# Building the first expert tile's rows on TensorE from on-chip data instead of an indirect gather

A Trainium2 kernel in raw Bass, reviewed for correctness before it was run.

## The reference

~~~python
import numpy as np
import jax
import jax.numpy as jnp
def _softmax(x, axis=-1):
    return jax.nn.softmax(x, axis=axis)
def _gelu(x):
    return jax.nn.gelu(x, approximate=True)
def _silu(x):
    return jax.nn.silu(x)
def _sigmoid(x):
    return jax.nn.sigmoid(x)
def _layernorm(x, axis=-1, eps=1e-05):
    m = jnp.mean(x, axis=axis, keepdims=True)
    v = jnp.var(x, axis=axis, keepdims=True)
    return (x - m) / jnp.sqrt(v + eps)
def _scatter_add(tgt, idx, src, axis=0):
    return tgt.at[idx].add(src)
def _segment_sum(src, seg, n):
    return jax.ops.segment_sum(src, seg, n)
kernel_name = 'mk_audio_tower_d1_tok_audfeat2048_r4_778e33'
def setup_inputs(seed: int=0):
    np.random.seed(seed)
    _w = jnp.asarray
    def _rec_inputs():
        import jax
        import jax.numpy as jnp
        _rk = jax.random.key(seed)
        x = -0.000392918 + 0.999932 * jax.random.normal(jax.random.fold_in(_rk, 1), (64, 125, 64), jnp.float32)
        return x
    x = _rec_inputs()
    def _L0_tok_setup():
        import jax, jax.numpy as jnp
        import numpy as np
        TIN = 16
        FEAT = 64
        IN_DIM = TIN * FEAT
        HDIM = 512
        EPS = 1e-06
        def layer_norm(x, gamma, beta, eps):
            mu = jnp.mean(x, axis=-1, keepdims=True)
            var = jnp.mean(jnp.square(x - mu), axis=-1, keepdims=True)
            return (x - mu) * jax.lax.rsqrt(var + eps) * gamma + beta
        key = jax.random.key(seed)
        ks = jax.random.split(key, 4)
        x = jax.random.normal(ks[0], (64, 1024, FEAT), dtype=jnp.float32)
        W = jax.random.normal(ks[1], (IN_DIM, HDIM), dtype=jnp.float32) / np.sqrt(IN_DIM)
        b = jnp.zeros((HDIM,), dtype=jnp.float32)
        g1 = jnp.ones((IN_DIM,), dtype=jnp.float32)
        b1 = jnp.zeros((IN_DIM,), dtype=jnp.float32)
        g2 = jnp.ones((HDIM,), dtype=jnp.float32)
        b2 = jnp.zeros((HDIM,), dtype=jnp.float32)
        return {'x': x, 'W': W, 'b': b, 'g1': g1, 'b1': b1, 'g2': g2, 'b2': b2}
    _L0_tok_all = _L0_tok_setup()
    _L0_tok_in = {k: v for k, v in _L0_tok_all.items() if k in ('W', 'b', 'g1', 'b1', 'g2', 'b2')}
    del _L0_tok_all
    def _L0_attn_setup():
        import jax, jax.numpy as jnp
        import numpy as np
        EPS_NORM = 1e-06
        EPS_Q = 1e-05
        def rmsnorm(x, g):
            var = jnp.mean(jnp.square(x), axis=-1, keepdims=True)
            return x * jax.lax.rsqrt(var + EPS_NORM) * g
        def act_quant(x):
            scale = 127.0 / jnp.clip(jnp.max(jnp.abs(x), axis=-1, keepdims=True), EPS_Q, None)
            return jnp.clip(jnp.round(x * scale), -128.0, 127.0) / scale
        def weight_quant(w):
            scale = 1.0 / jnp.clip(jnp.mean(jnp.abs(w)), EPS_Q, None)
            return jnp.clip(jnp.round(w * scale), -1.0, 1.0) / scale
        def ste(x, fn):
            return x + jax.lax.stop_gradient(fn(x) - x)
        def bitlinear(x, w, g):
            xn = rmsnorm(x, g)
            xq = ste(xn, act_quant)
            wq = ste(w, weight_quant)
            return jnp.einsum('bsd,od->bso', xq, wq)
        key = jax.random.key(seed)
        k1, k2, k3 = jax.random.split(key, 3)
        B, S, D, I = (4, 1024, 512, 1408)
        x = jax.random.normal(k1, (B, S, D), dtype=jnp.float32)
        w_gate = jax.random.normal(k2, (2 * I, D), dtype=jnp.float32) * D ** (-0.5)
        g_gate = jnp.ones((D,), dtype=jnp.float32)
        w_down = jax.random.normal(k3, (D, I), dtype=jnp.float32) * I ** (-0.5)
        g_down = jnp.ones((I,), dtype=jnp.float32)
        return {'x': x, 'w_gate': w_gate, 'g_gate': g_gate, 'w_down': w_down, 'g_down': g_down}
    _L0_attn_all = _L0_attn_setup()
    _L0_attn_in = {k: v for k, v in _L0_attn_all.items() if k in ('w_gate', 'g_gate', 'w_down', 'g_down')}
    del _L0_attn_all
    def _L0_ffn_setup():
        import jax, jax.numpy as jnp
        import numpy as np
        B, S, H, E, K, I = (2, 256, 512, 32, 8, 192)
        key = jax.random.key(seed)
        ks = jax.random.split(key, 5)
        scaled = lambda k, shp, fan: jax.random.normal(k, shp, jnp.float32) * fan ** (-0.5)
        return {'hidden_states': jax.random.normal(ks[0], (B, S, H), jnp.float32), 'router_w': scaled(ks[1], (E, H), H), 'w_gate': scaled(ks[2], (E, H, I), H), 'w_up': scaled(ks[3], (E, H, I), H), 'w_down': scaled(ks[4], (E, I, H), I)}
    _L0_ffn_all = _L0_ffn_setup()
    _L0_ffn_in = {k: v for k, v in _L0_ffn_all.items() if k in ('router_w', 'w_gate', 'w_up', 'w_down')}
    del _L0_ffn_all
    return {'x': x, 'L0_tok_W': _L0_tok_in['W'], 'L0_tok_b': _L0_tok_in['b'], 'L0_tok_g1': _L0_tok_in['g1'], 'L0_tok_b1': _L0_tok_in['b1'], 'L0_tok_g2': _L0_tok_in['g2'], 'L0_tok_b2': _L0_tok_in['b2'], 'L0_attn_w_gate': _L0_attn_in['w_gate'], 'L0_attn_g_gate': _L0_attn_in['g_gate'], 'L0_attn_w_down': _L0_attn_in['w_down'], 'L0_attn_g_down': _L0_attn_in['g_down'], 'L0_ffn_router_w': _L0_ffn_in['router_w'], 'L0_ffn_w_gate': _L0_ffn_in['w_gate'], 'L0_ffn_w_up': _L0_ffn_in['w_up'], 'L0_ffn_w_down': _L0_ffn_in['w_down']}
def reference(x, L0_tok_W, L0_tok_b, L0_tok_g1, L0_tok_b1, L0_tok_g2, L0_tok_b2, L0_attn_w_gate, L0_attn_g_gate, L0_attn_w_down, L0_attn_g_down, L0_ffn_router_w, L0_ffn_w_gate, L0_ffn_w_up, L0_ffn_w_down):
    import jax
    import jax.numpy as jnp
    def _L0_tok_ref(x, W, b, g1, b1, g2, b2):
        import jax, jax.numpy as jnp
        import numpy as np
        TIN = 16
        FEAT = 64
        IN_DIM = TIN * FEAT
        HDIM = 512
        EPS = 1e-06
        def layer_norm(x, gamma, beta, eps):
            mu = jnp.mean(x, axis=-1, keepdims=True)
            var = jnp.mean(jnp.square(x - mu), axis=-1, keepdims=True)
            return (x - mu) * jax.lax.rsqrt(var + eps) * gamma + beta
        bsz, T, F = x.shape
        n_patch = T // TIN
        x = x[:, :n_patch * TIN, :].reshape(bsz, n_patch, TIN * F)
        x = layer_norm(x, g1, b1, EPS)
        x = jnp.einsum('bpd,dh->bph', x, W) + b
        return layer_norm(x, g2, b2, EPS)
    def _L0_attn_ref(x, w_gate, g_gate, w_down, g_down):
        import jax, jax.numpy as jnp
        import numpy as np
        EPS_NORM = 1e-06
        EPS_Q = 1e-05
        def rmsnorm(x, g):
            var = jnp.mean(jnp.square(x), axis=-1, keepdims=True)
            return x * jax.lax.rsqrt(var + EPS_NORM) * g
        def act_quant(x):
            scale = 127.0 / jnp.clip(jnp.max(jnp.abs(x), axis=-1, keepdims=True), EPS_Q, None)
            return jnp.clip(jnp.round(x * scale), -128.0, 127.0) / scale
        def weight_quant(w):
            scale = 1.0 / jnp.clip(jnp.mean(jnp.abs(w)), EPS_Q, None)
            return jnp.clip(jnp.round(w * scale), -1.0, 1.0) / scale
        def ste(x, fn):
            return x + jax.lax.stop_gradient(fn(x) - x)
        def bitlinear(x, w, g):
            xn = rmsnorm(x, g)
            xq = ste(xn, act_quant)
            wq = ste(w, weight_quant)
            return jnp.einsum('bsd,od->bso', xq, wq)
        y = bitlinear(x, w_gate, g_gate)
        gate, v = jnp.split(y, 2, axis=-1)
        swiglu_out = gate * jax.nn.sigmoid(gate) * v
        z = bitlinear(swiglu_out, w_down, g_down)
        return z
    def _L0_ffn_ref(hidden_states, router_w, w_gate, w_up, w_down):
        import jax, jax.numpy as jnp
        import numpy as np
        B, S, H, E, K, I = (2, 256, 512, 32, 8, 192)
        Bq, Sq, Hd = hidden_states.shape
        x = hidden_states.reshape(-1, Hd)
        logits = x @ router_w.T
        probs = jax.nn.softmax(logits.astype(jnp.float32), axis=-1)
        rw, sel = jax.lax.top_k(probs, K)
        rw = rw / jnp.sum(rw, axis=-1, keepdims=True)
        rw = rw.astype(x.dtype)
        def body(acc, operand):
            e, wg, wu, wd = operand
            w_e = jnp.sum(jnp.where(sel == e, rw, jnp.zeros_like(rw)), axis=-1)
            h = jax.nn.silu(x @ wg) * (x @ wu)
            return (acc + h @ wd * w_e[:, None], None)
        acc0 = jnp.zeros_like(x)
        acc, _ = jax.lax.scan(body, acc0, (jnp.arange(E), w_gate, w_up, w_down))
        return acc.reshape(Bq, Sq, Hd)
    h = _L0_tok_ref(x, L0_tok_W, L0_tok_b, L0_tok_g1, L0_tok_b1, L0_tok_g2, L0_tok_b2)
    h = h + _L0_attn_ref(_layernorm(h, axis=-1), L0_attn_w_gate, L0_attn_g_gate, L0_attn_w_down, L0_attn_g_down)
    h = h + _L0_ffn_ref(_layernorm(h, axis=-1), L0_ffn_router_w, L0_ffn_w_gate, L0_ffn_w_up, L0_ffn_w_down)
    return h
_drawn_inputs = setup_inputs
def setup_inputs(seed=0):
    import zlib
    import numpy as np
    out = dict(_drawn_inputs(seed))
    spreads = {'L0_tok_b': (0.0, 0.1),
     'L0_tok_g1': (1.0, 0.2),
     'L0_tok_b1': (0.0, 0.1),
     'L0_tok_g2': (1.0, 0.2),
     'L0_tok_b2': (0.0, 0.1),
     'L0_attn_g_gate': (1.0, 0.2),
     'L0_attn_g_down': (1.0, 0.2)}
    factors = {}
    for name, (base, spread) in spreads.items():
        noise = np.random.default_rng([zlib.crc32(name.encode()), seed]).standard_normal(out[name].shape)
        drawn = base * np.exp(spread * noise) if base else spread * noise
        out[name] = jnp.asarray(drawn.astype(out[name].dtype))
    for name, factor in factors.items():
        out[name] = (out[name] * factor).astype(out[name].dtype)
    return out
~~~

## The kernel before

This version passed the check below.

Parts that the change does not touch are left out, as marked.

~~~python
import concourse.bass as bass
from concourse import mybir
from contextlib import ExitStack
F32 = mybir.dt.float32
F32R = mybir.dt.float32r
BF16 = mybir.dt.bfloat16
F16 = mybir.dt.float16
I32 = mybir.dt.int32
ALU = mybir.AluOpType
ACT = mybir.ActivationFunctionType
AX = mybir.AxisListType
NB, NPATCH, TIN, FEAT = 64, 7, 16, 64
TOK = NB * NPATCH
NG, G = 4, TOK // 4
KIN = TIN * FEAT
KC = KIN // 128
D = 512
DC = D // 128
I1 = 1408
IC = I1 // 128
NE, TOPK, IE = 32, 8, 192
P = 128
LIST = 32
LEAD = 4
FAR = 6
NL = 96
ROW = D + NE
ROWS = P + TOK
IB = IE - P
WG = 2 * 4 * IE
WCOLS = WG + 2 * D
MAGIC = 1.5 * 2.0 ** 23
QUANT_MAGIC = MAGIC + 0x3E00
R = 12
NLIST = 8
EPS6, EPS5 = 1e-6, 1e-5
UNPICKED = 1024.0
N_ROOTS = 6 * NG
# ... lines 39 to 46 left out
    eng.wait_ge(sem, value)
class Tile:
    def __init__(self, t):
        self.t, self.slot, self.two, self.four, self.eight = t, t % R, t % 2, t % 4, t % 8
    def upto(self, d=0):
        return self.t + d + 1
    def loaded(self):
        return 16 * (self.t // R + 1)
    def gathered(self):
        return 16 * (self.t // 8 + 1)
    def added(self):
        return 16 * (self.t // 2 + 1)
class Quad:
    def __init__(self, k, i):
        self.k, self.i, self.two, self.eight = k, i, i, i
    def upto(self, d=0):
        return 2 * self.k + (NE + self.i + d + 1)
    def first_list(self):
        return NLIST * self.k + 4 * self.i
    def lists(self, u):
        return R * self.k + (NE + 4 * self.i + u + 1)
    def slot_of(self, u):
        return (NE + 4 * self.i + u) % R
    def loaded(self, u):
        return 16 * self.k + 16 * ((NE + 4 * self.i + u) // R + 1)
    def rest_loaded(self):
        return 16 * self.k + 16
    def gathered(self):
        return 16 * self.k + 16 * (NE // 8 + 1)
def pairs_of(eng, pairs_i, table_ready):
    eng.wait_ge(table_ready, 2)
    n_pairs = eng.value_load(pairs_i[0:1, 0:1], min_val=1, max_val=11)
    with eng.Fori(0, n_pairs) as k:
        yield k, n_pairs
def program(nc, x, w_tok, vecs, gb1, w_in, w_down, g_down, w_router, ffn, out):
    rows_dram = nc.dram_tensor("token_rows", (ROWS, ROW), F32).ap()
    acc_dram = [nc.dram_tensor(f"sum{n}", (ROWS, D), F32).ap() for n in range(2)]
    ctx = ExitStack()
    with ctx:
        def sb(name, shape, dt):
            return ctx.enter_context(nc.sbuf_tensor(name, shape, dt))
        def sem(name):
            return ctx.enter_context(nc.semaphore(name))
# ... lines 90 to 99 left out
        _, g2_bc, b2_bc, gin_bc = [early(D)[0:G, :] for _ in range(4)]
        gdn_bc = early(I1)[0:G, :]
        junk = early(3 * D // 2).bitcast(BF16)
        at[0] = 0
        rows = early(NG * ROW)[0:G, :].rearrange("p (g r) -> p g r", g=NG)
        early(4 * ROW)
        got = scrap[:, 0:8 * ROW].rearrange("p (s r) -> p s r", s=8)
        early(TOK)
        y_list = early(2 * D).rearrange("p (s d) -> p s d", s=2)
        swg = big[0:G, 22 * D - 2 * I1:22 * D].rearrange("p (s i) -> p s i", s=2)
        w_t = sb("w_t", [128, DC * 2 * I1], BF16)
        w_t4 = w_t[:, :].rearrange("p (c o) -> p c o", c=DC)
        w_t32 = w_t[:, :].bitcast(F32)
        spare = [0]
        def after(cols):
            spare[0] += cols
            assert spare[0] <= DC * I1
            return w_t32[:, spare[0] - cols:spare[0]]
        xr_t = after(2 * DC * G).rearrange("p (s c t) -> p s c t", s=2, c=DC)
# ... lines 119 to 192 left out
        t_a = sb("t_a", [NE, NL], F32)
        t_b = sb("t_b", [NE, NL], F32)
        owner = sb("owner", [NE, NL], F16)
        shift = sb("shift", [NE, NL], F16)
        owner_row = sb("owner_row", [1, NL], I32)
        pairs_f = sb("pairs_f", [1, 1], F32)
        pairs_i = sb("pairs_i", [1, 1], I32)
        token = sb("token", [128, TOK], F16)
        no_row = sb("no_row", [128, 1], F32)
        iota_p2 = sb("iota_p2", [128, 1], F32)
        sought = sb("sought", [128, NL // 4], F32)
        gate_w = sb("gate_w", [128, 2], F32)
        pick = sb("pick", [NE, 2, 128], F16)
        owns = sb("owns", [128, 2, NE], F32)
        gate_junk = sb("gate_junk", [128, 2, NE], F32)
        hit = sb("hit", [128, TOK], F16)
        idx_f = sb("idx_f", [128, 8], F32)
        idx = sb("idx", [128, 8], I32)
        add_idx = sb("add_idx", [128, 8], I32)
        warm_out = sb("warm_out", [1, 4], F32)
        ps = ctx.enter_context(nc.psum_tensor("ps", [128, 8, 512], F32))
# ... lines 214 to 220 left out
        HALF = I1 // 2
        POOL_COLS = 5 * 128
# ... lines 223 to 226 left out
        def low_half(t):
            return t.bitcast(F16)[:, 0::2]
        def got_at(s):
            return (s + 4) % 8
        def patch_bank(g, c):
# ... lines 232 to 296 left out
        xrt_ready = sem("xrt_ready")
        logit_done = sem("logit_done")
        logit_read = sem("logit_read")
        max_ready = sem("max_ready")
        exp_ready = sem("exp_ready")
        gate_ready = sem("gate_ready")
        rows_out = sem("rows_out")
        sums_ready = sem("sums_ready")
        gather_go = sem("gather_go")
        scatter_go = sem("scatter_go")
        mask_ready = sem("mask_ready")
        rank_done = sem("rank_done")
        count_done = sem("count_done")
        sum_ready = sem("sum_ready")
        count_ready = sem("count_ready")
        place_ready = sem("place_ready")
        over_ready = sem("over_ready")
        start_done = sem("start_done")
        owner_ready = sem("owner_ready")
# ... lines 316 to 342 left out
        ABS_COLS = (slice(0, 8), slice(8, 8 + DC))
        ABS_PART = [0, 3, 6, 9, 11, 14, 17, 20, 22]
        WIN_PART = [0, 6, 11, 17, 22]
        DOWN_PART = [0, 3, 6, 9, 11]
# ... lines 347 to 355 left out
        def _(sp):
# ... lines 357 to 376 left out
            sp.dma_start(rw_t[:, :, :], w_router.rearrange("p (c e) -> p c e", c=DC)).then_inc(ld_late, 16)
            sp.wait_ge(consts, 1)
            sp.dma_start(rows_dram[TOK:ROWS, :], zeros[:, :]).then_inc(rows_out, 16)
            for n in range(2):
                sp.dma_start(acc_dram[n][TOK:ROWS, :], zeros[:, 0:D]).then_inc(sums_ready, 16)
            for n in range(2):
                for g in range(NG):
                    sp.dma_start(acc_dram[n][g * G:(g + 1) * G, :], zeros[0:G, 0:D]).then_inc(sums_ready, 16)
            def load_expert(t):
                n, cols = t % R, WCOLS if t % 2 == 0 else WG + D
                sp.dma_start(slots[n][:, 0:cols], ffn[t, :, 0:cols]).then_inc(ld_gu[n], 16)
# ... lines 388 to 399 left out
            sp.wait_ge(swg_rest_ready, 1)
            sp.wait_ge(ssq2_ready, NG)
            load_expert(7)
            load_expert(8)
            sp.wait_ge(q2t_done, NG + 1)
            load_expert(9)
            for g in range(NG):
                sp.wait_ge(row_ready, g + 1)
                sp.dma_start(rows_v[:, g, 0:D], rows[:, g, 0:D]).then_inc(rows_out, 16)
            sp.wait_ge(gate_ready, NG)
            sp.dma_start(rows_v[:, :, D:ROW], rows[:, :, D:ROW]).then_inc(rows_out, 16)
            sp.wait_ge(z_done, NG)
            load_expert(10)
            sp.wait_ge(xt_done, 1)
            load_expert(11)
            for t in range(R, NE):
                sp.wait_ge(y_done, t - R + (1 if t % 2 else 2))
                load_expert(t)
            for k, n_pairs in pairs_of(sp, pairs_i, table_ready):
                for n in range(NLIST):
                    s = (NE + n) % R
                    e = sp.value_load(owner_row[0:1, bass.ds(NLIST * k + n, 1)], min_val=0, max_val=NE - 1)
# ... lines 422 to 432 left out
        def _(pool):
            chain = [0]
            def link(ins):
                chain[0] += 1
                ins.then_inc(pool_chain, 1)
                pool.wait_ge(pool_chain, chain[0])
            link(nc.gpsimd.memset(ones[:, :], 1.0))
            link(nc.gpsimd.memset(ident[:, :], 0.0))
# ... lines 441 to 452 left out
            nc.gpsimd.memset(unshift[:, :], -1536.0)
            nc.gpsimd.memset(zeros[:, :], 0.0).then_inc(consts, 1)
            roots = [0]
            def root(count=1):
                for _ in range(count):
                    n = roots[0]
                    roots[0] += 1
                    pool.wait_ge(root_ready, n + 1)
                    nc.gpsimd.tensor_tensor(root_out[:, n:n + 1], root_in[:, n:n + 1], minus_half[:, :], ALU.pow
                                            ).then_inc(root_done, 1)
            def down_gain(g):
                if g == 0:
                    pool.wait_ge(ld_late, 32)
                pool.wait_ge(swi_ready, g + 1)
                if g >= 2:
                    pool.wait_ge(q2t_done, g - 1)
                for a, b in ((0, HALF), (HALF, I1)) if g < NG - 1 else ((0, POOL_COLS),):
                    nc.gpsimd.tensor_tensor(swg[:, g % 2, a:b], swi[:, g % 2, a:b], gdn_bc[:, a:b], ALU.mult
                                            ).then_inc(swg_ready, 1)
                    yield
            def order_masks():
                link(nc.gpsimd.memset(before[:, :, :], 2.0))
                yield
                nc.gpsimd.affine_select(out=before[:, :, :], in_=before[:, :, :], compare_op=ALU.is_gt, fill=0.0,
                                        base=0, pattern=[[-G, NG], [1, TOK]], channel_multiplier=-1).then_inc(consts, 1)
                yield
            def routing_consts():
                link(nc.gpsimd.memset(before_e[:, :], 1.0))
                nc.gpsimd.affine_select(out=before_e[:, :], in_=before_e[:, :], compare_op=ALU.is_gt, fill=0.0,
                                        base=0, pattern=[[1, NE]], channel_multiplier=-1).then_inc(consts, 1)
                nc.gpsimd.memset(ones16[:, :], 1.0).then_inc(consts, 1)
                nc.gpsimd.memset(far16[:, :], UNPICKED).then_inc(consts, 1)
                for t, pattern, base, mult in ((iota_e, [[0, 1]], 0, 1), (iota_e16, [[0, 1]], 0, 1), (iota_t, [[1, NL]], 0, 0),
                                               (token, [[1, NG], [NG, G]], -TOK, -1),
                                               (no_row, [[0, 1]], TOK, 1), (iota_p2, [[0, 1]], 0, 2)):
                    nc.gpsimd.iota(t[:, :], pattern=pattern, base=base, channel_multiplier=mult,
                                   allow_small_or_imprecise_dtypes=True).then_inc(consts, 1)
            def levels_down(m):
                if m == 0:
                    pool.wait_ge(tot_read, 2)
                w = w_down_raw[:, DOWN_PART[m]:DOWN_PART[m + 1], :]
                nc.gpsimd.tensor_scalar(w, w, wscale[:, 1:2], MAGIC, ALU.mult, ALU.add).then_inc(pool_level_ready, 1)
            masks = order_masks()
            gains = [down_gain(g) for g in range(NG)]
# ... lines 497 to 512 left out
            root()
            next(gains[1])
            root()
            next(gains[2])
            next(gains[2])
            root()
            next(gains[3])
            root(1 + NG)
            nc.gpsimd.memset(place[:, :], 0.0).then_inc(consts, 1)
            def gather(m):
                s = m.eight
                pool.wait_ge(idx_ready, m.upto())
                if isinstance(m, Quad) and not isinstance(m.k, int):
                    pool.wait_ge(hid_ready, m.upto(-2))
                else:
                    wait(pool, hid_ready, m.upto(-8))
                pool.sem_inc(gather_go, 1)
                rows_ = bass.IndirectOffsetOnAxis(ap=idx[:, s:s + 1], axis=0)
                if isinstance(m, Tile) and m.t < 8:
                    nc.gpsimd.indirect_dma_start(got[:, got_at(s), :], None, rows_dram[:, :], rows_).then_inc(ld_got[s], 16)
                else:
                    nc.gpsimd.indirect_dma_start(got[:, got_at(s), :], None, rows_dram[:, :], rows_, bounds_check=TOK - 1,
                                                 oob_is_err=False).then_inc(ld_got[s], 16)
            def scatter(m):
                if m.t == NE - 1:
                    pool.wait_ge(y_last, 1)
                else:
                    pool.wait_ge(y_ready, m.upto())
                pool.wait_ge(add_ready, m.upto())
                if m.t >= 2:
                    pool.wait_ge(added[m.two], m.added() - 16)
                pool.sem_inc(scatter_go, 1)
                nc.gpsimd.indirect_dma_start(acc_dram[m.two][:, :],
                                             bass.IndirectOffsetOnAxis(ap=add_idx[:, m.eight:m.eight + 1], axis=0),
                                             y[:, m.four, :], None, compute_op=ALU.add).then_inc(added[m.two], 16)
            pool.wait_ge(rows_out, 16 * (NG + 2))
            for t in range(LEAD):
                gather(Tile(t))
            pool.wait_ge(sums_ready, 16 * 2 * (NG + 1))
            for t in range(NE):
                for m in (sought_early(t), sought_in(t)):
                    if m:
                        gather(m)
                if t % 2 and t >= 3:
                    scatter(Tile(t - 3))
                    scatter(Tile(t - 2))
            scatter(Tile(NE - 2))
            scatter(Tile(NE - 1))
            for k, n_pairs in pairs_of(pool, pairs_i, table_ready):
                for i in range(2):
                    gather(Quad(k + 1, i))
            for g in range(NG):
                for n in range(2):
                    pool.wait_ge(ld_part[n][g], 16)
                nc.gpsimd.tensor_tensor(part[0][:, g, :], part[0][:, g, :], part[1][:, g, :], ALU.add).then_inc(both_ready, 1)
            for i in range(2):
                pool.wait_ge(ld_got[i], 16 * n_pairs + 16 * (NE // 8 + 1))
        @block.scalar
        def _(act):
            act.dma_start(vec_row, vecs.rearrange("(a n) -> a n", a=1)).then_inc(ld_vec, 16)
            act.dma_start(gb_c[:, :], gb1).then_inc(ld_patch, 16)
            def spread(n):
                act.wait_ge(bc_done, n)
                dst = (None, g2_bc, b2_bc, gin_bc)[n]
                nc.scalar.activation(dst[:, :], bank(2 + n)[0:G, :], ACT.Copy).then_inc(bc_ready, 1)
            def patch_half(g):
                act.wait_ge(t1_done, g + 1)
# ... lines 580 to 623 left out
            def silu1(g):
# ... lines 625 to 630 left out
                nc.scalar.activation(swi[:, g % 2, :], bank(0, 3)[0:G, 0:I1], ACT.Silu, scale=deq[:, g:g + 1]
                                     ).then_inc(sig_ready, 1)
            act.wait_ge(consts, 1)
            prepare(0, ACT.Silu)
            spread(1)
# ... lines 636 to 665 left out
            def square2(g):
                act.wait_ge(swi_ready, g + 1)
                scrap(ssq2_ready, g + 1)
                nc.scalar.activation(junk[0:G, 0:I1], swi[:, g % 2, :], ACT.Square, accum_out=ssq[:, 4 + g:5 + g]
                                     ).then_inc(ssq2_ready, 1)
            def scale2(g, first=True, last=True):
                act.wait_ge(fscale_ready, g + 1)
                a, b = 0 if first else 6 * 128, I1 if last else 6 * 128
# ... lines 674 to 690 left out
            def copy_xrt(g):
# ... lines 692 to 694 left out
                nc.scalar.activation(xr_t[:, g % 2, :, :], bank(3 + g % 2)[:, 0:DC * G].rearrange("p (c t) -> p c t", c=DC),
                                     ACT.Copy).then_inc(xrt_ready, 1)
            square2(0)
            copy_q1t(3)
# ... lines 699 to 719 left out
                                     accum_out=psum8[:, g:g + 1]).then_inc(sum_ready, 1)
                nc.scalar.activation(expo[:, g, :], logits[:, g, :], ACT.Exp, bias=neg_max[:, g:g + 1]).then_inc(exp_ready, 1)
            copy_xrt(1)
            copy_xrt(2)
            exponents(0)
            copy_xrt(3)
            for g in range(1, NG):
                exponents(g)
            act.wait_ge(rank_done, 1)
            act.wait_ge(consts, 12)
            nc.scalar.activation(place[0:NE, :], bank(0)[0:NE, 0:TOK], ACT.Copy).then_inc(place_ready, 1)
            prepare(2, ACT.Silu)
            def x_turned(m):
                act.wait_ge(xt_done, m.upto())
                nc.scalar.activation(x_t[:, m.two, :, :], bank(2 + m.two).rearrange("p (c t) -> p c t", c=4), ACT.Copy
                                     ).then_inc(xt_ready, 1)
            def silu(m):
                wait(act, hid_ready, m.upto(-1))
                nc.scalar.activation(sg[:, :], bank(m.two)[:, 0:IE], ACT.Silu).then_inc(silu_ready, 1)
            def y_out(m):
                act.wait_ge(y_done, m.upto())
                if m.t >= 4:
                    act.wait_ge(added[m.two], m.added() - 32)
                nc.scalar.activation(y[:, m.four, :], bank(4 + m.two), ACT.Copy).then_inc(y_ready, 1)
            def y_list_out(m):
                act.wait_ge(y_done, m.lists(3))
                nc.scalar.activation(y_list[:, m.i, :], bank(4 + m.i), ACT.Copy).then_inc(y_ready, 1)
            x_turned(Tile(0))
            for t in range(NE):
                m = Tile(t)
                if t and t + 1 < NE:
                    x_turned(Tile(t + 1))
                if t % 2 and t >= 3:
                    y_out(Tile(t - 3))
                    y_out(Tile(t - 2))
                act.wait_ge(gu_done, t + 1)
                silu(m)
# ... lines 757 to 771 left out
        def _(pe):
            def transpose_patch(g):
# ... lines 774 to 779 left out
                last.then_inc(t1_done, 1)
            def keep_busy(count, b=3):
                for _ in range(count):
                    nc.tensor.matmul(bank(b)[:, 0:TOK], ident16[0:G, :], before[:, 0, :], start=True, stop=True)
# ... lines 784 to 901 left out
            def logits_product(g):
# ... lines 903 to 909 left out
                last.then_inc(logit_done, 1)
            pe.wait_ge(consts, 1)
            spread_row(1)
            spread_row(2)
# ... lines 914 to 962 left out
            def rank(g):
                pe.wait_ge(mask_ready, g + 1)
                nc.tensor.matmul(bank(0)[0:NE, g * G:(g + 1) * G], mask[:, g, :], unmask16[:, :], start=False, stop=False)
                return nc.tensor.matmul(bank(0)[0:NE, 0:TOK], mask[:, g, :], before[:, g, :], start=False, stop=g == NG - 1)
            pe.wait_ge(consts, 11)
            nc.tensor.matmul(bank(0)[0:NE, 0:TOK], far16[:, :], ones16[0:1, 0:1].broadcast_to([1, TOK]), start=True, stop=False)
            transpose_row(3)
# ... lines 970 to 977 left out
            def place_row(m):
                pe.wait_ge(idx_ready, m.upto(-1))
                nc.tensor.matmul(bank(7)[:, 0:TOK], ident16[:, m.t:m.t + 1].broadcast_to([128, 128]), place[:, :],
                                 start=True, stop=True).then_inc(place_done, 1)
            def place_lists(m):
                pe.wait_ge(idx_ready, m.upto(-1))
                pe.wait_ge(pick_ready, 2 * m.k + (m.i + 1))
                nc.tensor.matmul(bank(7)[:, TOK:TOK + NE], pick[:, m.i, :], ident_h[0:NE, 0:NE], start=True, stop=True)
                nc.tensor.matmul(bank(7)[:, 0:TOK], pick[:, m.i, :], place[0:NE, :], start=True, stop=True).then_inc(place_done, 1)
            def gate_up(m):
                wg = gate_up_of(m.slot)
                pe.wait_ge(xt_ready, m.upto())
                pe.wait_ge(ld_gu[m.slot], m.loaded())
                wait(pe, hid_ready, m.upto(-2))
                dst = bank(m.two)[:, 0:2 * IE].rearrange("p (n i) -> p n i", n=2)
                for c in range(4):
                    last = nc.tensor.matmul(dst, x_t[:, m.two, c, :], wg[:, :, c, :], start=c == 0, stop=c == 3)
                last.then_inc(gu_done, 1)
            def gate_up_lists(m, first=0, end=4):
                if first == 0:
                    pe.wait_ge(xt_ready, m.upto())
                    pe.wait_ge(hid_ready, m.upto(-2))
                for c in range(first, end):
                    for u in range(4):
                        n, rows_ = m.slot_of(u), slice(u * LIST, (u + 1) * LIST)
                        if c == 0:
                            pe.wait_ge(ld_gu[n], m.loaded(u))
                        last = nc.tensor.matmul(bank(m.two)[rows_, 0:2 * IE].rearrange("p (n i) -> p n i", n=2),
                                                x_t[:, m.two, c, rows_], gate_up_of(n)[:, :, c, :], start=c == 0, stop=c == 3)
                        if c == 3:
                            last.then_inc(gu_done, R - NLIST + 1 if m.i == 1 and u == 3 else 1)
            def transpose_x(m):
                pe.wait_ge(ld_got[m.eight], m.gathered())
                wait(pe, xt_ready, m.upto(-2))
                for c in range(4):
                    last = nc.tensor.transpose(bank(2 + m.two)[:, c * P:(c + 1) * P], got[:, got_at(m.eight), c:D:4], ident[:, :])
                last.then_inc(xt_done, 1)
            def down_two(t):
                for m in (Tile(t), Tile(t + 1)):
                    pe.wait_ge(ht_ready, m.upto())
                    wait(pe, y_ready, m.upto(-2))
                    nc.tensor.matmul(bank(4 + m.two), h_t[:, m.two, 0, :], down_of(m.slot), start=True, stop=False)
                for m in (Tile(t), Tile(t + 1)):
# ... lines 1021 to 1023 left out
            def down_lists(m, first=0, end=2):
                if first == 0:
                    pe.wait_ge(ht_ready, m.upto())
                    pe.wait_ge(y_ready, m.upto(-2 - m.i))
                    pe.wait_ge(y_last, 1)
                for c in range(first, end):
                    for u in range(4):
# ... lines 1031 to 1034 left out
                        else:
                            nc.tensor.matmul(bank(4 + m.two)[rows_, :], h_t[rest_rows(n), m.two, 1, rows_], down_rest_of(n),
                                             start=False, stop=True
                                             ).then_inc(y_done, R - NLIST + 1 if m.i == 1 and u == 3 else 1)
            def transpose_h(m):
                pe.wait_ge(hid_ready, m.upto())
                wait(pe, ht_ready, m.upto(-1))
                nc.tensor.transpose(bank(6)[:, 0:P], hid[:, m.two, 0:P], ident[:, :])
                if isinstance(m, Tile):
# ... lines 1044 to 1049 left out
            def spread_lists(two):
                for g, i in ((0, 0), (1, 0), (0, 1), (2, 0), (1, 1), (3, 0), (2, 1), (3, 1)):
                    m = two[i]
                    if g == 0:
                        pe.wait_ge(y_ready, m.upto(-1))
                        pe.wait_ge(where_ready, 2 * m.k + (m.i + 1))
                    last = nc.tensor.matmul(bank(g)[0:G, :], where[:, m.i, g * G:(g + 1) * G], y_list[:, m.i, :],
# ... lines 1057 to 1061 left out
                nc.tensor.matmul(bank(6)[0:NE, 2 * P:2 * P + 1], before_e[:, :], n_over[:, :], start=True, stop=True)
                nc.tensor.matmul(bank(6)[0:1, 2 * P + 1:2 * P + 2], n_over[:, :], ones[0:NE, 0:1], start=True, stop=True
                                 ).then_inc(start_done, 1)
            def list_tables():
                pe.wait_ge(owner_ready, 1)
                nc.tensor.matmul(bank(6)[:, 2 * P:2 * P + NL], ones16[:, :], shift[:, :], start=True, stop=True)
                nc.tensor.matmul(bank(6)[0:1, 2 * P + NL:2 * P + 2 * NL], iota_e16[:, :], owner[:, :], start=True, stop=True
                                 ).then_inc(tables_done, 1)
            pe.wait_ge(place_ready, 1)
            for t, b in ((0, 7), (1, 4), (2, 5), (3, 6)):
                nc.tensor.matmul(bank(b)[:, 0:TOK], ident16[:, t:t + 1].broadcast_to([128, 128]), place[:, :],
                                 start=True, stop=True).then_inc(place_done, 1)
            pe.wait_ge(count_ready, 1)
            for n in range(LEAD):
                pe.wait_ge(idx_ready, n + 1)
                keep_busy(3)
            pe.wait_ge(gather_go, 3)
            keep_busy(4)
            transpose_x(Tile(0))
            for t in range(NE):
                if t and t + 1 < NE:
                    transpose_x(Tile(t + 1))
                if sought_early(t):
                    place_row(sought_early(t))
                    gate_up(Tile(t))
                    place_row(sought_in(t))
                elif t == 0:
                    gate_up(Tile(t))
                    place_row(sought_in(t))
                    transpose_x(Tile(1))
                else:
                    m = sought_in(t)
                    if isinstance(m, Tile):
                        place_row(m)
                    elif m:
                        place_lists(m)
                    gate_up(Tile(t))
                if t and t % 2 == 0:
                    transpose_h(Tile(t - 1))
                if t % 2 == 0:
# ... lines 1102 to 1136 left out
        def _(dve):
# ... lines 1138 to 1149 left out
            PATCH, TOKEN, HIDDEN, ROWS_ = (k * NG for k in range(4))
# ... lines 1151 to 1272 left out
            def row(g, n):
                nc.vector.tensor_scalar(rows[:, g, 0:D], h[:, g, :], mean(ROWS_, g), get_power(n), ALU.subtract, ALU.mult
                                        ).then_inc(row_ready, 1)
            def top(g):
                dve.wait_ge(logit_done, g + 1)
# ... lines 1278 to 1280 left out
                link(nc.vector.max(top8[:, g, :], row))
                nc.vector.tensor_scalar(neg_max[:, g:g + 1], top8[:, g, 0:1], -1.0, None, ALU.mult).then_inc(max_ready, 1)
                link(nc.vector.match_replace(zapped[:, :], top8[:, g, :], row, -3.0e38))
                nc.vector.tensor_tensor(mask[:, g, :], zapped[:, :], row, ALU.not_equal).then_inc(mask_ready, 1)
            norms = [0] * NG
            dve.wait_ge(consts, 1)
            patch_moments(0)
            patch_norm(0)
# ... lines 1289 to 1372 left out
            def shares(a, b):
# ... lines 1374 to 1376 left out
                dve.wait_ge(mask_ready, b)
                for g in range(a, b):
                    nc.vector.scalar_tensor_tensor(rows[:, g, D:ROW], expo[:, g, :], psum8[:, g:g + 1], mask[:, g, :],
                                                   ALU.mult, ALU.mult).then_inc(gate_ready, 1)
            shares(0, 2)
            top(3)
            shares(2, NG)
            dve.wait_ge(count_done, 1)
            nc.vector.tensor_scalar(count[:, :], bank(1)[0:NE, 0:1], 1.0, -float(P), ALU.mult, ALU.add).then_inc(count_ready, 1)
            def find(m, b=7):
                s = m.eight
                mine = iota_p2[:, 0:1]
                if isinstance(m, Quad):
                    q = 2 * m.k + m.i
                    mine = sought[:, q:q + 1] if isinstance(q, int) else sought[:, bass.ds(q, 1)]
                dve.wait_ge(place_done, m.upto())
                if isinstance(m, Quad):
                    nc.vector.tensor_copy(owns[:, m.i, :], bank(7)[:, TOK:TOK + NE]).then_inc(owns_ready, 1)
                nc.vector.scalar_tensor_tensor(hit[:, :], bank(b)[:, 0:TOK], mine, token[:, :], ALU.is_equal, ALU.mult,
                                               accum_out=idx_f[:, s:s + 1]).then_inc(hit_ready, 1)
                dve.wait_ge(hit_ready, m.upto())
                nc.vector.tensor_scalar(idx[:, s:s + 1], idx_f[:, s:s + 1], no_row[:, 0:1], None, ALU.add).then_inc(idx_ready, 1)
            def keep(m):
                if m.t >= 8:
                    dve.wait_ge(added[m.two], m.added() - 64)
                nc.vector.tensor_copy(add_idx[:, m.eight:m.eight + 1], idx[:, m.eight:m.eight + 1]).then_inc(add_ready, 1)
            def weigh(m, gate):
                dve.wait_ge(silu_ready, m.upto())
                wait(dve, ht_done, m.upto(-2))
                nc.vector.scalar_tensor_tensor(hid[:, m.two, 0:IE], bank(m.two)[:, IE:2 * IE], gate, sg[:, :],
                                               ALU.mult, ALU.mult).then_inc(hid_ready, 1)
            def turn_back(m):
                dve.wait_ge(ht_done, m.upto())
                nc.vector.tensor_copy(h_t[:, m.two, :, :], bank(6)[:, 0:2 * P].rearrange("p (c t) -> p c t", c=2)
                                      ).then_inc(ht_ready, 1)
            def list_counts():
                dve.wait_ge(count_ready, 1)
                link(nc.vector.tensor_scalar(n_over[:, :], count[:, :], 1.0 / LIST, 0.5 - 0.5 / LIST, ALU.mult, ALU.add))
                link(nc.vector.tensor_scalar(n_over[:, :], n_over[:, :], MAGIC, -MAGIC, ALU.add, ALU.add))
                nc.vector.tensor_scalar(n_over[:, :], n_over[:, :], 0.0, None, ALU.max).then_inc(over_ready, 1)
            def list_owners():
                dve.wait_ge(start_done, 1)
# ... lines 1419 to 1421 left out
                link(nc.vector.tensor_scalar(pairs_f[:, :], pairs_f[:, :], MAGIC, -MAGIC, ALU.add, ALU.add))
                nc.vector.tensor_scalar(pairs_i[:, :], pairs_f[:, :], 1.0, None, ALU.max).then_inc(table_ready, 1)
                link(nc.vector.tensor_scalar(t_a[:, :], iota_t[:, :], start[:, 0:1], None, ALU.subtract))
                link(nc.vector.tensor_scalar(t_b[:, :], t_a[:, :], 0.0, None, ALU.is_ge))
# ... lines 1426 to 1434 left out
                                      ).then_inc(pick_ready, 1)
            def list_sought():
                dve.wait_ge(tables_done, 1)
                for u in range(4):
                    rows_ = slice(u * LIST, (u + 1) * LIST)
                    nc.vector.tensor_scalar(sought[rows_, :], bank(6)[rows_, 2 * P + u:2 * P + NL:4], iota_p2[rows_, 0:1],
                                            2.0 * (P - u * LIST), ALU.add, ALU.add)
                nc.vector.tensor_copy(owner_row[:, :], bank(6)[0:1, 2 * P + NL:2 * P + 2 * NL]).then_inc(table_ready, 1)
                dve.wait_ge(table_ready, 2)
            for t, b in ((0, 7), (1, 4), (2, 5), (3, 6)):
                find(Tile(t), b)
            for t in range(NE):
                m = Tile(t)
                if sought_early(t):
                    find(sought_early(t))
                elif t and sought_in(t):
                    find(sought_in(t))
                if t and t % 2 == 0:
                    turn_back(Tile(t - 1))
                dve.wait_ge(ld_got[m.eight], m.gathered())
                weigh(m, got[:, got_at(m.eight), D + t:D + t + 1])
                if t == 0 or sought_early(t):
                    find(sought_in(t))
                if t == 3:
                    list_counts()
                if t == 4:
                    list_owners()
                if t == 8:
                    list_sought()
# ... lines 1464 to 1470 left out
            m = Tile(NE - 1)
            dve.wait_ge(y_done, m.upto())
            dve.wait_ge(added[m.two], m.added() - 32)
            nc.vector.tensor_copy(y[:, m.four, :], bank(4 + m.two)).then_inc(y_last, 1)
            for k, n_pairs in pairs_of(dve, pairs_i, table_ready):
# ... lines 1476 to 1481 left out
                for m in two:
                    dve.wait_ge(ld_got[m.eight], m.gathered())
                    dve.wait_ge(owns_ready, 2 * k + (m.i + 1))
                    nc.vector.scalar_tensor_tensor(gate_junk[:, m.i, :], got[:, got_at(m.eight), D:ROW], 1.0, owns[:, m.i, :],
# ... lines 1486 to 1497 left out
            for g in range(NG):
                dve.wait_ge(both_ready, g + 1)
                dve.wait_ge(h_ready, 4 * n_pairs + (g + 1))
                nc.vector.tensor_tensor(result[:, g, :], part[0][:, g, :], h[:, g, :], ALU.add).then_inc(fin_ready, 1)
def laid_out(x, w_tok, b_tok, g1, b1, g2, b2, w_in, g_in, w_down, g_down, w_router, we_gate, we_up, we_down):
# ... lines 1503 to 1517 left out
_ARGS = ["x", "L0_tok_W", "L0_tok_b", "L0_tok_g1", "L0_tok_b1", "L0_tok_g2", "L0_tok_b2", "L0_attn_w_gate",
         "L0_attn_g_gate", "L0_attn_w_down", "L0_attn_g_down", "L0_ffn_router_w", "L0_ffn_w_gate", "L0_ffn_w_up",
         "L0_ffn_w_down"]
def kernel(**inputs):
# ... lines 1522 to 1526 left out
    for name, a in laid_out(*[np.asarray(inputs[n]) for n in _ARGS]).items():
        arrays[name] = np.ascontiguousarray(a)
        args.append(nc.dram_tensor(name, a.shape, mybir.dt.from_np(a.dtype), kind="ExternalInput").ap())
    out = nc.dram_tensor("out_0", (NB, NPATCH, D), F32, kind="ExternalOutput").ap()
# ... lines 1531 to 1534 left out
~~~

## The change

The first expert's tile no longer waits for the token rows to travel to DRAM and back through an indirect gather. TensorE turns expert 0's ranks into columns, VectorE compares them with 0, 2, 4, … to form a one-hot matrix `chosen`, and two accumulated matmuls pick the token rows and expert 0's share straight from `rows`. ScalarE and VectorE put the results into the `got` slot that tile 0 used before. Tiles 1 to 3 are found and gathered first, the gather counts of slot 0 drop by one, and expert 10's weights load earlier.

~~~diff
--- before.py
+++ after.py
@@ -52,9 +52,9 @@
         return self.t + d + 1
     def loaded(self):
         return 16 * (self.t // R + 1)
     def gathered(self):
-        return 16 * (self.t // 8 + 1)
+        return 16 * (self.t // 8 + (1 if self.eight else 0))
     def added(self):
         return 16 * (self.t // 2 + 1)
 class Quad:
     def __init__(self, k, i):
@@ -71,9 +71,9 @@
         return 16 * self.k + 16 * ((NE + 4 * self.i + u) // R + 1)
     def rest_loaded(self):
         return 16 * self.k + 16
     def gathered(self):
-        return 16 * self.k + 16 * (NE // 8 + 1)
+        return 16 * self.k + 16 * (NE // 8 + self.i)
 def pairs_of(eng, pairs_i, table_ready):
     eng.wait_ge(table_ready, 2)
     n_pairs = eng.value_load(pairs_i[0:1, 0:1], min_val=1, max_val=11)
     with eng.Fori(0, n_pairs) as k:
@@ -105,8 +105,9 @@
         early(4 * ROW)
         got = scrap[:, 0:8 * ROW].rearrange("p (s r) -> p s r", s=8)
         early(TOK)
         y_list = early(2 * D).rearrange("p (s d) -> p s d", s=2)
+        chosen = y_list[0:G, 0, 0:NG * P].rearrange("p (g t) -> p g t", g=NG)
         swg = big[0:G, 22 * D - 2 * I1:22 * D].rearrange("p (s i) -> p s i", s=2)
         w_t = sb("w_t", [128, DC * 2 * I1], BF16)
         w_t4 = w_t[:, :].rearrange("p (c o) -> p c o", c=DC)
         w_t32 = w_t[:, :].bitcast(F32)
@@ -198,8 +199,9 @@
         pairs_f = sb("pairs_f", [1, 1], F32)
         pairs_i = sb("pairs_i", [1, 1], I32)
         token = sb("token", [128, TOK], F16)
         no_row = sb("no_row", [128, 1], F32)
+        iota_two = sb("iota_two", [G, P], F32)
         iota_p2 = sb("iota_p2", [128, 1], F32)
         sought = sb("sought", [128, NL // 4], F32)
         gate_w = sb("gate_w", [128, 2], F32)
         pick = sb("pick", [NE, 2, 128], F16)
@@ -302,8 +304,14 @@
         gate_ready = sem("gate_ready")
         rows_out = sem("rows_out")
         sums_ready = sem("sums_ready")
         gather_go = sem("gather_go")
+        rank_turned = sem("rank_turned")
+        chosen_ready = sem("chosen_ready")
+        chosen_done = sem("chosen_done")
+        chosen_out = sem("chosen_out")
+        share_done = sem("share_done")
+        share_ready = sem("share_ready")
         scatter_go = sem("scatter_go")
         mask_ready = sem("mask_ready")
         rank_done = sem("rank_done")
         count_done = sem("count_done")
@@ -405,12 +413,12 @@
             load_expert(9)
             for g in range(NG):
                 sp.wait_ge(row_ready, g + 1)
                 sp.dma_start(rows_v[:, g, 0:D], rows[:, g, 0:D]).then_inc(rows_out, 16)
+            sp.wait_ge(z_done, NG)
+            load_expert(10)
             sp.wait_ge(gate_ready, NG)
             sp.dma_start(rows_v[:, :, D:ROW], rows[:, :, D:ROW]).then_inc(rows_out, 16)
-            sp.wait_ge(z_done, NG)
-            load_expert(10)
             sp.wait_ge(xt_done, 1)
             load_expert(11)
             for t in range(R, NE):
                 sp.wait_ge(y_done, t - R + (1 if t % 2 else 2))
@@ -483,9 +491,10 @@
                 nc.gpsimd.memset(ones16[:, :], 1.0).then_inc(consts, 1)
                 nc.gpsimd.memset(far16[:, :], UNPICKED).then_inc(consts, 1)
                 for t, pattern, base, mult in ((iota_e, [[0, 1]], 0, 1), (iota_e16, [[0, 1]], 0, 1), (iota_t, [[1, NL]], 0, 0),
                                                (token, [[1, NG], [NG, G]], -TOK, -1),
-                                               (no_row, [[0, 1]], TOK, 1), (iota_p2, [[0, 1]], 0, 2)):
+                                               (no_row, [[0, 1]], TOK, 1), (iota_p2, [[0, 1]], 0, 2),
+                                               (iota_two, [[2, P]], 0, 0)):
                     nc.gpsimd.iota(t[:, :], pattern=pattern, base=base, channel_multiplier=mult,
                                    allow_small_or_imprecise_dtypes=True).then_inc(consts, 1)
             def levels_down(m):
                 if m == 0:
@@ -518,11 +527,13 @@
             root()
             next(gains[3])
             root(1 + NG)
             nc.gpsimd.memset(place[:, :], 0.0).then_inc(consts, 1)
-            def gather(m):
+            def gather(m, nth=None):
                 s = m.eight
-                pool.wait_ge(idx_ready, m.upto())
+                pool.wait_ge(idx_ready, nth or m.upto())
+                if isinstance(m, Tile) and m.t == LEAD:
+                    pool.wait_ge(share_done, 1)
                 if isinstance(m, Quad) and not isinstance(m.k, int):
                     pool.wait_ge(hid_ready, m.upto(-2))
                 else:
                     wait(pool, hid_ready, m.upto(-8))
@@ -545,10 +556,10 @@
                 nc.gpsimd.indirect_dma_start(acc_dram[m.two][:, :],
                                              bass.IndirectOffsetOnAxis(ap=add_idx[:, m.eight:m.eight + 1], axis=0),
                                              y[:, m.four, :], None, compute_op=ALU.add).then_inc(added[m.two], 16)
             pool.wait_ge(rows_out, 16 * (NG + 2))
-            for t in range(LEAD):
-                gather(Tile(t))
+            for t in range(1, LEAD):
+                gather(Tile(t), t)
             pool.wait_ge(sums_ready, 16 * 2 * (NG + 1))
             for t in range(NE):
                 for m in (sought_early(t), sought_in(t)):
                     if m:
@@ -565,9 +576,9 @@
                 for n in range(2):
                     pool.wait_ge(ld_part[n][g], 16)
                 nc.gpsimd.tensor_tensor(part[0][:, g, :], part[0][:, g, :], part[1][:, g, :], ALU.add).then_inc(both_ready, 1)
             for i in range(2):
-                pool.wait_ge(ld_got[i], 16 * n_pairs + 16 * (NE // 8 + 1))
+                pool.wait_ge(ld_got[i], 16 * n_pairs + 16 * (NE // 8 + i))
         @block.scalar
         def _(act):
             act.dma_start(vec_row, vecs.rearrange("(a n) -> a n", a=1)).then_inc(ld_vec, 16)
             act.dma_start(gb_c[:, :], gb1).then_inc(ld_patch, 16)
@@ -725,9 +736,9 @@
             copy_xrt(3)
             for g in range(1, NG):
                 exponents(g)
             act.wait_ge(rank_done, 1)
-            act.wait_ge(consts, 12)
+            act.wait_ge(consts, 13)
             nc.scalar.activation(place[0:NE, :], bank(0)[0:NE, 0:TOK], ACT.Copy).then_inc(place_ready, 1)
             prepare(2, ACT.Silu)
             def x_turned(m):
                 act.wait_ge(xt_done, m.upto())
@@ -743,8 +754,10 @@
                 nc.scalar.activation(y[:, m.four, :], bank(4 + m.two), ACT.Copy).then_inc(y_ready, 1)
             def y_list_out(m):
                 act.wait_ge(y_done, m.lists(3))
                 nc.scalar.activation(y_list[:, m.i, :], bank(4 + m.i), ACT.Copy).then_inc(y_ready, 1)
+            act.wait_ge(chosen_done, 1)
+            nc.scalar.activation(got[:, got_at(0), 0:D], bank(3), ACT.Copy).then_inc(chosen_out, 1)
             x_turned(Tile(0))
             for t in range(NE):
                 m = Tile(t)
                 if t and t + 1 < NE:
@@ -1005,10 +1018,33 @@
                         last = nc.tensor.matmul(bank(m.two)[rows_, 0:2 * IE].rearrange("p (n i) -> p n i", n=2),
                                                 x_t[:, m.two, c, rows_], gate_up_of(n)[:, :, c, :], start=c == 0, stop=c == 3)
                         if c == 3:
                             last.then_inc(gu_done, R - NLIST + 1 if m.i == 1 and u == 3 else 1)
+            first_tile = Tile(0)
+            def turn_ranks():
+                for g in range(NG):
+                    last = nc.tensor.matmul(bank(2)[0:G, 4 + g:5 + g], place[:, g * G:(g + 1) * G], ident_h[:, 0:1],
+                                            start=True, stop=True)
+                last.then_inc(rank_turned, 1)
+            def choose_rows():
+                for g in range(NG):
+                    pe.wait_ge(chosen_ready, g + 1)
+                    last = nc.tensor.matmul(bank(3), chosen[:, g, :], rows[:, g, 0:D], start=g == 0, stop=g == NG - 1)
+                last.then_inc(chosen_done, 1)
+            def choose_shares():
+                pe.wait_ge(gate_ready, NG)
+                pe.wait_ge(count_ready, 1)
+                for g in range(NG):
+                    last = nc.tensor.matmul(bank(1)[:, 16:17], chosen[:, g, :], rows[:, g, D:D + 1], start=g == 0, stop=g == NG - 1)
+                last.then_inc(share_done, 1)
+            def first_place(t, b):
+                nc.tensor.matmul(bank(b)[:, 0:TOK], ident16[:, t:t + 1].broadcast_to([128, 128]), place[:, :],
+                                 start=True, stop=True).then_inc(place_done, 1)
             def transpose_x(m):
-                pe.wait_ge(ld_got[m.eight], m.gathered())
+                if m is first_tile:
+                    pe.wait_ge(chosen_out, 1)
+                else:
+                    pe.wait_ge(ld_got[m.eight], m.gathered())
                 wait(pe, xt_ready, m.upto(-2))
                 for c in range(4):
                     last = nc.tensor.transpose(bank(2 + m.two)[:, c * P:(c + 1) * P], got[:, got_at(m.eight), c:D:4], ident[:, :])
                 last.then_inc(xt_done, 1)
@@ -1067,18 +1103,17 @@
                 nc.tensor.matmul(bank(6)[:, 2 * P:2 * P + NL], ones16[:, :], shift[:, :], start=True, stop=True)
                 nc.tensor.matmul(bank(6)[0:1, 2 * P + NL:2 * P + 2 * NL], iota_e16[:, :], owner[:, :], start=True, stop=True
                                  ).then_inc(tables_done, 1)
             pe.wait_ge(place_ready, 1)
-            for t, b in ((0, 7), (1, 4), (2, 5), (3, 6)):
-                nc.tensor.matmul(bank(b)[:, 0:TOK], ident16[:, t:t + 1].broadcast_to([128, 128]), place[:, :],
-                                 start=True, stop=True).then_inc(place_done, 1)
-            pe.wait_ge(count_ready, 1)
-            for n in range(LEAD):
-                pe.wait_ge(idx_ready, n + 1)
-                keep_busy(3)
-            pe.wait_ge(gather_go, 3)
-            keep_busy(4)
-            transpose_x(Tile(0))
+            turn_ranks()
+            first_place(1, 4)
+            pe.wait_ge(row_ready, NG)
+            choose_rows()
+            first_place(2, 5)
+            first_place(3, 6)
+            first_place(0, 7)
+            transpose_x(first_tile)
+            choose_shares()
             for t in range(NE):
                 if t and t + 1 < NE:
                     transpose_x(Tile(t + 1))
                 if sought_early(t):
@@ -1088,8 +1123,9 @@
                 elif t == 0:
                     gate_up(Tile(t))
                     place_row(sought_in(t))
                     transpose_x(Tile(1))
+                    pe.wait_ge(share_ready, 1)
                 else:
                     m = sought_in(t)
                     if isinstance(m, Tile):
                         place_row(m)
@@ -1382,20 +1418,21 @@
             top(3)
             shares(2, NG)
             dve.wait_ge(count_done, 1)
             nc.vector.tensor_scalar(count[:, :], bank(1)[0:NE, 0:1], 1.0, -float(P), ALU.mult, ALU.add).then_inc(count_ready, 1)
-            def find(m, b=7):
+            def find(m, b=7, nth=None):
                 s = m.eight
+                nth = nth or m.upto()
                 mine = iota_p2[:, 0:1]
                 if isinstance(m, Quad):
                     q = 2 * m.k + m.i
                     mine = sought[:, q:q + 1] if isinstance(q, int) else sought[:, bass.ds(q, 1)]
-                dve.wait_ge(place_done, m.upto())
+                dve.wait_ge(place_done, nth)
                 if isinstance(m, Quad):
                     nc.vector.tensor_copy(owns[:, m.i, :], bank(7)[:, TOK:TOK + NE]).then_inc(owns_ready, 1)
                 nc.vector.scalar_tensor_tensor(hit[:, :], bank(b)[:, 0:TOK], mine, token[:, :], ALU.is_equal, ALU.mult,
                                                accum_out=idx_f[:, s:s + 1]).then_inc(hit_ready, 1)
-                dve.wait_ge(hit_ready, m.upto())
+                dve.wait_ge(hit_ready, nth)
                 nc.vector.tensor_scalar(idx[:, s:s + 1], idx_f[:, s:s + 1], no_row[:, 0:1], None, ALU.add).then_inc(idx_ready, 1)
             def keep(m):
                 if m.t >= 8:
                     dve.wait_ge(added[m.two], m.added() - 64)
@@ -1440,19 +1477,29 @@
                     nc.vector.tensor_scalar(sought[rows_, :], bank(6)[rows_, 2 * P + u:2 * P + NL:4], iota_p2[rows_, 0:1],
                                             2.0 * (P - u * LIST), ALU.add, ALU.add)
                 nc.vector.tensor_copy(owner_row[:, :], bank(6)[0:1, 2 * P + NL:2 * P + 2 * NL]).then_inc(table_ready, 1)
                 dve.wait_ge(table_ready, 2)
-            for t, b in ((0, 7), (1, 4), (2, 5), (3, 6)):
-                find(Tile(t), b)
+            dve.wait_ge(rank_turned, 1)
+            dve.wait_ge(consts, 12)
+            for g in range(NG):
+                nc.vector.tensor_scalar(chosen[:, g, :], iota_two[:, :], bank(2)[0:G, 4 + g:5 + g], None, ALU.is_equal
+                                        ).then_inc(chosen_ready, 1)
+            for nth, (t, b) in enumerate(((1, 4), (2, 5), (3, 6), (0, 7)), 1):
+                find(Tile(t), b, nth)
+            dve.wait_ge(share_done, 1)
+            nc.vector.tensor_copy(got[:, got_at(0), D:D + 1], bank(1)[:, 16:17]).then_inc(share_ready, 1)
             for t in range(NE):
                 m = Tile(t)
                 if sought_early(t):
                     find(sought_early(t))
                 elif t and sought_in(t):
                     find(sought_in(t))
                 if t and t % 2 == 0:
                     turn_back(Tile(t - 1))
-                dve.wait_ge(ld_got[m.eight], m.gathered())
+                if t:
+                    dve.wait_ge(ld_got[m.eight], m.gathered())
+                else:
+                    dve.wait_ge(share_ready, 1)
                 weigh(m, got[:, got_at(m.eight), D + t:D + t + 1])
                 if t == 0 or sought_early(t):
                     find(sought_in(t))
                 if t == 3:
~~~

## The check

The check is the build for the chip, then a run in the instruction-level simulator with its race detector on. The run must end, and the outputs must be finite and agree with the reference within bounds. The ways it can end:

A. it passes
B. a data race: two accesses to the same memory (SBUF, PSUM or DRAM) that nothing orders, a PSUM bank conflict among them
C. a semaphore race: a wait that different increments can meet, or an increment or clear that is not ordered with a wait and can change what the wait sees
D. deadlock or hang: instructions wait on each other for ever, whether the build finds the cycle, the simulator stops, or the run times out
E. NaN or inf turns up in an output or on the way
F. wrong values: finite, but they differ from the reference by more than the check allows
G. a read of memory that was never written or still holds another tile's data, or an access out of bounds
H. the build refuses the kernel: no space, an operand or instruction that the hardware rules do not allow, or a check of the builder such as low-precision accumulation
I. the chip stops the program with an error

## The review, before the run

**Counts on `ld_got`.** Slot 0 loses tile 0's gather.
- Tile 8 now waits for 16·1, tile 16 for 32 and tile 24 for 48.
- Quad (0,0) waits for 16·4, which is three tiles plus itself. Quad (0,1) waits for 16·5.
- The final wait, `16 * n_pairs + 16 * (NE // 8 + i)`, equals 3+1+n_pairs gathers for slot 0 and 4+1+n_pairs for slot 1. These match.

**New order 1, 2, 3, 0.** `place_done`, `hit_ready` and `idx_ready` count 1 to 4 in that order, and `nth` follows. `gather(Tile(t), t)` waits for the right find. `place_row(Tile(4))` waits for `idx_ready` 4, now tile 0's read of bank 7. Safe.

**`consts`.** There is one more iota, so `place`'s memset is number 13 and `act` waits for 13. VectorE waits for 12, which covers `iota_two`. TensorE keeps 11, enough as long as the masks precede the routing constants.

**PSUM.**
- Bank 2: the ranks are read before `chosen_ready` 4, and TensorE waits for that before the transpose overwrites the bank.
- Bank 3: the earlier `copy_xrt` reads precede `place_ready`. `chosen_out` precedes tile 1's transpose.
- Bank 1: `count_ready` precedes the share product. `pe.wait_ge(share_ready, 1)` precedes `gate_up(Tile(1))`.
- No two of the new accumulation groups are open at once in one bank.
- The rank column is a pointer scalar in PSUM, which the Trainium skill's PSUM page does not count against the one-tensor limit.

**SBUF reuse.** `rows` lies under `got` slots 0 to 3, which tiles 4 to 7 fill. `gather` of tile 4 waits for `share_done`, and `choose_rows` precedes that on TensorE. `chosen` lies in `y_list`, which is written only after much later `y_done` counts. Tile 8's gather into slot 4 waits for `hid_ready` 1.

**Deadlock.** TensorE waits on `chosen_ready`, `chosen_out`, `gate_ready` and `count_ready`. Each producer reaches its increment without needing a later TensorE step. A hidden waiter on `gather_go`, which now counts one less, is the only open point.

**Numerics.** Ranks are even and below 1024 when picked; unpicked ones are at least 1024, and `iota_two` ends at 254. Empty columns select zeros, as the pad rows did.

**Initialisation of the tile-0 slot (least trust).** The old gather of tile 0 had no bounds check (`m.t < 8`), so it wrote all 544 columns of `got[:, 4, :]` on 128 partitions. Rows without a token came from the zeroed pad rows. The new code writes only `got[:, got_at(0), 0:D]` and `D:D+1`. Columns D+1 to D+31, `scrap` columns 2689 to 2719, are written by nobody in this phase.

Tile 8 is the next user. Its gather has `bounds_check=TOK - 1, oob_is_err=False`, so a partition whose index is `TOK + p` is skipped and keeps its old bytes. Expert 8 has about 448·8/32 = 112 tokens, so some 16 partitions are likely skipped. `weigh` then reads `D + t`, column D+8, on all 128 partitions.

The visible earlier tenants of these columns of `scrap` cover only `[0:G]`, 112 partitions. Unless a hidden 128-partition buffer once covered these columns, partitions 112 to 127 hold the simulator's NaN fill.

By the arithmetic alone, in tile 8 the NaN enters `hid`; its row of `y` goes to a pad row. By the same arithmetic the quads are worse. `got[:, got_at(m.eight), D:ROW]` times `owns` is summed over all 32 columns, so a NaN makes the gate NaN. `spread_lists` then multiplies `y_list` by a one-hot matrix, and 0·NaN spoils every token.

If a 128-partition buffer such as the token weights did lie there, the stale values are finite and end in pad rows or under zeros, and the kernel passes.

**Space.** `iota_two` adds 512 bytes per partition; the total is not visible. The earlier load of expert 10 keeps its `z_done` wait.

Chances: A 30, B 5, C 1, D 4, E 37, F 3, G 16, H 3, I 1.

Forecast: E

## The result

The version produced NaN or inf.

~~~text
NonfiniteError: scrap has 9 nan elements, 7.03125%
~~~

## The repair

A later version passed the same check. Against the failing version:

~~~diff
--- before.py
+++ after.py
@@ -533,19 +533,19 @@
                 pool.wait_ge(idx_ready, nth or m.upto())
                 if isinstance(m, Tile) and m.t == LEAD:
                     pool.wait_ge(share_done, 1)
                 if isinstance(m, Quad) and not isinstance(m.k, int):
                     pool.wait_ge(hid_ready, m.upto(-2))
                 else:
                     wait(pool, hid_ready, m.upto(-8))
                 pool.sem_inc(gather_go, 1)
                 rows_ = bass.IndirectOffsetOnAxis(ap=idx[:, s:s + 1], axis=0)
-                if isinstance(m, Tile) and m.t < 8:
+                if isinstance(m, Tile) and m.t <= 8:
                     nc.gpsimd.indirect_dma_start(got[:, got_at(s), :], None, rows_dram[:, :], rows_).then_inc(ld_got[s], 16)
                 else:
                     nc.gpsimd.indirect_dma_start(got[:, got_at(s), :], None, rows_dram[:, :], rows_, bounds_check=TOK - 1,
                                                  oob_is_err=False).then_inc(ld_got[s], 16)
             def scatter(m):
                 if m.t == NE - 1:
                     pool.wait_ge(y_last, 1)
                 else:
                     pool.wait_ge(y_ready, m.upto())
~~~

## Why

**The fault.** Slot `got_at(0)` = 4 lost the one gather sure to write it in full. In the version before, `gather(Tile(0))` met `m.t < 8` and ran with no bounds check. It wrote all `ROW` = 544 columns of `got[:, 4, :]` on 128 partitions. A partition without a token has index `TOK + p`, at most 575, which is a row of `rows_dram[TOK:ROWS, :]` that SyncE had zeroed.

The change drops that gather and puts two narrower writes in its place:

- `nc.scalar.activation(got[:, got_at(0), 0:D], bank(3), ACT.Copy)`
- `nc.vector.tensor_copy(got[:, got_at(0), D:D + 1], bank(1)[:, 16:17])`

Columns D+1 to D+31 of the slot (columns 2689 to 2719 of `scrap`) now have no writer for tile 0. Tile 0 itself reads only columns 0:D and D, so it is safe.

**Order of events.**
1. Tile 8 is the next user of slot 4. Since 8 < 8 is false, its gather takes the branch with `bounds_check=TOK - 1, oob_is_err=False`.
2. A partition whose rank has no token gets `TOK + p`, which is above 447, and the gather skips it. That partition keeps its old bytes.
3. In columns 0:D the old bytes are tile 0's finite values. In column D+8 they were never written on at least some partitions, and the simulator fills such memory with NaN.
4. VectorE's `weigh(m, got[:, got_at(m.eight), D + t:D + t + 1])` with t = 8 reads that column on all 128 partitions.

**The message.** Nine elements are 7.03125% of exactly 128, so the operand had 128 elements, which fits a [128, 1] column of `scrap`. The transposes read 128 × 128 elements, the quads' gate product reads 128 × 32, and `chosen` has 112 partitions; none of these fits. Tiles 16 and 24 read the slot later, after tile 8 would already have met the same gap.

Ranks fill partitions from 0 upward, so the skipped ones are the tail. If that whole tail is NaN, or all of it from partition 112 on, expert 8 has 119 tokens. That count is inferred, not printed.

**The repair.** Its only changed line is `if isinstance(m, Tile) and m.t <= 8:`. Tile 8's gather now runs unbounded and reads zeroed pad rows for the missing tokens. `pool.wait_ge(rows_out, 16 * (NG + 2))` comes before it, so those rows and the shares are in DRAM. All 544 columns on 128 partitions of slot 4 are then written before `weigh` reads them. Tiles 16 and 24 and the even quad may still skip partitions, but they now find finite bytes, as in the first version.

This cures the fault. Each of the eight slots again gets one complete gather: tiles 1 to 7 for seven slots and tile 8 for slot 4. The repaired version keeps the matmul selection, the new counts and the moved weight load, and it passes, so none of those had to be undone to cure this failure.

**Not settled.** The message names no instruction; tile 8's `weigh` is deduced from the operand's size and the code. Whether partitions 0 to 111 of these columns held an older tenant's finite data is also open, since the allocator and parts of the earlier phases are left out.

## On a chip

Possibly: the skipped partitions would hold whatever bytes SBUF last had there, not a NaN fill. Finite leftovers that do not overflow would go to pad rows or meet zeros, as stale rows already do in the version that passed, but a leftover NaN, inf or very large pattern that lasts until the quads could spread through 0·NaN in `spread_lists`. This rests on the code; nothing shown says what SBUF holds at the start, and no chip run is shown.

## The review in hindsight

The review named the cause and chose the right letter. The deciding step was to compare the columns the old gather wrote with those the new code writes: "The new code writes only `got[:, got_at(0), 0:D]` and `D:D+1`." It then looked up the slot's next user, tile 8, and saw that a bounds-checked gather leaves skipped partitions as they were. It named the reader, column D+8 in `weigh`, and expected some 16 skipped partitions; nine NaN elements turned up.

It kept 30 for A because a left-out 128-partition buffer could have covered the columns. That was a fair doubt about lines not printed, and the run removed it for at least nine partitions.

The passage on the quads was not needed for the verdict. The operand size in the message points to the [128, 1] read in tile 8, before any quad.

## What to carry to other kernels

When a full-width write to a reused buffer slot gives way to narrower writes, list the columns and partitions that lose their writer and follow the slot to its next users, not only to the tile being changed. A gather that skips out-of-range rows does not initialise all of its destination, so where the skipped partitions are read later, each slot needs one complete write before the first skipping gather, and the stale bytes left there must be harmless. If a condition such as `m.t < 8` stands for "first gather into the slot", move it whenever that first gather moves.
